# A change to a kernel

A Trainium2 kernel in Tile. Each change is traced through the code before it is run; then its result is given, and at the end why.

## The inputs

From the reference program:

~~~python
kernel_name = 'mk_adaln_d1_jaxref_r4_48d38d'
~~~

The reference program's inputs, by name, type and shape:

~~~text
L0_attn_x: float32 [4, 1024, 256]
L0_attn_w_qkv: float32 [768, 256]
L0_attn_b_qkv: float32 [768]
L0_attn_w_o: float32 [256, 256]
L0_attn_b_o: float32 [256]
L0_ffn_gate_weight: float32 [32, 256]
L0_ffn_e_score_correction_bias: float32 [32]
L0_ffn_experts_gate_up: float32 [32, 256, 256]
L0_ffn_experts_down: float32 [32, 256, 128]
L0_ffn_shared_gate_w: float32 [256, 256]
L0_ffn_shared_up_w: float32 [256, 256]
L0_ffn_shared_down_w: float32 [256, 256]
L0_c: float32 [4, 256]
L0_wmod: float32 [256, 1536]
~~~

## The kernel

This version passes the check below. Lines that stand in the diff are not repeated here, as marked.

~~~python
from contextlib import ExitStack
import concourse.bass as bass
import concourse.tile as tile
from concourse import mybir
# ... lines 5 to 10 stand in the diff
P = 128
B, S, D = 4, 1024, 256
H, HD = 16, 16
NG = H // 4
NT = B * S // P
TB = S // P
# ... lines 17 to 22 stand in the diff
TAKEN = 3.0e38
@with_exitstack
def kernel_body(
    ctx: ExitStack,
    tc: tile.TileContext,
    x: bass.AP,
    cT: bass.AP,
    wmod: bass.AP,
    wqT: bass.AP,
    wkT: bass.AP,
    wvT: bass.AP,
    bq: bass.AP,
    bk: bass.AP,
    bv: bass.AP,
    woT: bass.AP,
    bo: bass.AP,
    sel: bass.AP,
    gateT: bass.AP,
    ebias: bass.AP,
    guT: bass.AP,
    dnT: bass.AP,
    sguT: bass.AP,
    sdnT: bass.AP,
    out: bass.AP,
# ... lines 47 to 53 stand in the diff
    def pair(name):
        return ps2.tile([P, 2, 512], F32, tag="pair", name=name)
    def bank(name):
        return ps1.tile([P, 512], F32, tag="bank", name=name)
    x_sb = const.tile([P, NT, D], F32, name="x_sb")
    x_v = x.rearrange("(t p) d -> p t d", p=P)
    out_v = out.rearrange("(t p) d -> p t d", p=P)
    nc.sync.dma_start(out=x_sb[:, 0:TB, :], in_=x_v[:, 0:TB, :])
    ident = const.tile([P, P], F32, name="ident")
    make_identity(nc, ident)
    nhalf = const.tile([P, TB], F32, name="nhalf")
# ... lines 65 to 74 stand in the diff
            for s in list(steps):
                if next(s, s) is s:
                    steps.remove(s)
    lnp = ctx.enter_context(tc.tile_pool(name="lnp", bufs=2))
    attn = ExitStack()
    wp = attn.enter_context(tc.tile_pool(name="wp", bufs=1))
    wq_sb = wp.tile([P, KK, 4 * P], F32, name="wq_sb")
    wk_sb = wp.tile([P, KK, 4 * P], F32, name="wk_sb")
    wv_sb = wp.tile([P, KK, 4 * P], F32, name="wv_sb")
    wo_sb = wp.tile([P, 4, D], F32, name="wo_sb")
    bq_sb = wp.tile([P, NG], F32, name="bq_sb")
    bk_sb = wp.tile([P, NG], F32, name="bk_sb")
# ... lines 87 to 92 stand in the diff
        nc.scalar.dma_start(out=cT_sb, in_=cT)
        nc.scalar.dma_start(out=wmod_sb, in_=wmod)
        for dst, src in (
            (wq_sb, wqT), (wk_sb, wkT), (wv_sb, wvT), (bq_sb, bq), (bk_sb, bk),
            (bv_sb, bv.partition_broadcast(P)),
            (wo_sb, woT), (bo_sb, bo.partition_broadcast(P)), (sel_sb, sel),
        ):
            nc.scalar.dma_start(out=dst, in_=src)
        for b in range(1, B):
            nc.sync.dma_start(
                out=x_sb[:, b * TB : (b + 1) * TB, :], in_=x_v[:, b * TB : (b + 1) * TB, :]
# ... lines 104 to 110 stand in the diff
                    nc.tensor.matmul(
                        pm[:, j * B : (j + 1) * B],
                        wmod_sb[:, kk, part * D + j * P : part * D + (j + 1) * P],
                        sc[:, kk, :],
                        start=(kk == 0),
                        stop=(kk == KK - 1),
                    )
            pv = pm[:, : KK * B].rearrange("p (j b) -> p j b", b=B)
            if one:
# ... lines 120 to 158 stand in the diff
                    xn[:, i, :], x_sb[:, b * TB + t, :],
# ... lines 160 to 172 stand in the diff
    ap2 = attn.enter_context(tc.tile_pool(name="ap2", bufs=2))
    ap4 = attn.enter_context(tc.tile_pool(name="ap4", bufs=4))
    mxs = []
    for i in range(2):
        mx = wp.tile([P, TB, P], F32, name=f"mx_{i}")
        nc.gpsimd.memset(mx, 0.0)
        mxs.append(mx)
# ... lines 180 to 186 stand in the diff
            for kk in range(KK):
                nc.tensor.matmul(
                    pv, hT[b][:, kk, t * P : (t + 1) * P], wv_sb[:, kk, :],
                    start=(kk == 0), stop=(kk == KK - 1),
                )
            nc.vector.tensor_add(v_sb[b][:, t, :], pv, bv_sb)
            yield
    def project(n):
        b, hg = divmod(n, NG)
        qTs[n] = ap2.tile([P, S], F32, name=f"qT_{n}", tag="qT")
        kTs[n] = ap2.tile([P, S], F32, name=f"kT_{n}", tag="kT")
        for w in (wq_sb, wk_sb):
            for half in range(2):
                pq = bank(f"pq_{n}_{half}")
                for kk in range(KK):
                    nc.tensor.matmul(
                        pq, w[:, kk, hg * P : (hg + 1) * P],
                        hT[b][:, kk, half * 512 : (half + 1) * 512],
                        start=(kk == 0), stop=(kk == KK - 1),
                    )
                if w is wq_sb:
                    q_v = qTs[n].rearrange("p (j c a) -> p j c a", j=4, c=4)
                    nc.scalar.activation(
                        q_v[:, :, :, half * 32 : (half + 1) * 32],
                        pq.rearrange("p (a c j) -> p j c a", c=4, j=4),
                        AF.Identity, bias=bq_sb[:, hg : hg + 1],
                    )
                else:
                    nc.scalar.activation(
                        kTs[n][:, half * 512 : (half + 1) * 512], pq,
                        AF.Identity, bias=bk_sb[:, hg : hg + 1],
                    )
    def max_steps(n):
        qT, kT, mx = qTs[n], kTs[n], mxs[n % 2]
        part = ap2.tile([P, 2, TB, 4], F32, name=f"part_{n}", tag="part")
        for i in range(TB):
            for half in range(2):
                for g in (2, 3, 0, 1):
                    rows = slice(32 * g, 32 * g + 32)
                    s1 = bank(f"s1_{n}_{i}_{half}_{g}")
                    nc.tensor.matmul(
                        s1, qT[rows, i * P : (i + 1) * P],
                        kT[rows, half * 512 : (half + 1) * 512],
                        start=True, stop=True,
                    )
                    nc.vector.tensor_reduce(part[:, half, i, g : g + 1], s1, AX.X, ALU.max)
                    yield
        nc.vector.tensor_max(
            mx.rearrange("p i (g r) -> p i g r", r=32)[:, :, :, 0], part[:, 0], part[:, 1]
        )
    def take_off_maxima(n):
        qT, mx = qTs[n], mxs[n % 2]
        for half in range(2):
            pmx = bank(f"pmx_{n}_{half}")
            for i in range(4):
                nc.tensor.transpose(
                    pmx[:, i * P : (i + 1) * P], mx[:, half * 4 + i, :], ident
                )
            cols = slice(half * 512, (half + 1) * 512)
            nc.vector.tensor_sub(qT[:, cols], qT[:, cols], pmx)
    def attend_steps(n):
        qT, kT = qTs[n], kTs[n]
        oTs[n] = ap2.tile([P, 4, 4, 64], F32, name=f"oT_{n}", tag="oT")
        po = pair(f"po_{n}")
        behind = None
        for kc in range(TB):
            pTs = []
            for half in range(2):
                pT = ap4.tile([P, 4, 512], F32, name=f"pT_{n}_{kc}_{half}", tag="pT")
                pTs.append(pT)
                cols = slice(half * 512, (half + 1) * 512)
                for g in range(4):
                    rows = slice(32 * g, 32 * g + 32)
                    s2 = bank(f"s2_{n}_{kc}_{half}_{g}")
                    nc.tensor.matmul(
                        s2, kT[rows, kc * P : (kc + 1) * P], qT[rows, cols],
                        start=True, stop=True,
                    )
                    nc.scalar.activation(pT[:, g, :], s2, AF.Exp, scale=1.0 / HD**0.5)
                    yield
            if behind is not None:
                values(n, *behind, po)
            behind = (kc, pTs)
        values(n, *behind, po)
        ov = ap2.tile([P, 2, 512], F32, name=f"ov_{n}", tag="ov")
        nc.vector.tensor_copy(ov, po)
        pos[n] = ov
    def values(n, kc, pTs, po):
        b, hg = divmod(n, NG)
        for g in range(4):
            v0 = hg * P + 32 * g
            for j in range(4):
                nc.tensor.matmul(
                    po[32 * j : 32 * j + 32, g // 2, (g % 2) * 256 : (g % 2 + 1) * 256],
                    v_sb[b][:, kc, v0 : v0 + 32],
                    pTs[j // 2][:, g, (j % 2) * 256 : (j % 2 + 1) * 256],
                    start=(kc == 0 and g % 2 == 0), stop=(kc == TB - 1),
                    skip_group_check=True,
                )
    def normalize(n, pr):
        ov = pos[n][:, pr, :]
        pd = bank(f"pd_{n}_{pr}")
        nc.tensor.matmul(pd, sel_sb, ov, start=True, stop=True)
        rd = ap2.tile([P, 512], F32, name=f"rd_{n}_{pr}", tag="rd")
        nc.vector.reciprocal(rd, pd)
        nc.vector.tensor_mul(
            oTs[n][:, :, 2 * pr : 2 * pr + 2, :].rearrange("p c g a -> p g c a"),
            ov.rearrange("p (g c a) -> p g c a", g=2, c=4),
            rd.rearrange("p (g c a) -> p g c a", g=2, c=4),
        )
    def project_out(n):
        b, hg = divmod(n, NG)
        pp = bank(f"pp_{n}")
        for i in range(2):
            for c in range(4):
                nc.tensor.matmul(
                    pp[:, i * D : (i + 1) * D],
                    oTs[n][:, c, 2 * i : 2 * i + 2, :].rearrange("p g a -> p (g a)"),
                    wo_sb[:, c, :],
                    start=(c == 0), stop=(c == 3),
                )
        tmp = ap2.tile([P, 2, D], F32, name=f"tmp_{n}", tag="tmp")
        nc.vector.tensor_add(
            tmp, pp.rearrange("p (i d) -> p i d", d=D),
            bo_sb.unsqueeze(1).to_broadcast([P, 2, D]),
        )
        xs = x_sb[:, b * TB + 2 * hg : b * TB + 2 * hg + 2, :]
        for i in range(2):
            nc.gpsimd.tensor_mul(tmp[:, i, :], tmp[:, i, :], ga[:, b, :])
        nc.gpsimd.tensor_add(xs, xs, tmp)
    NU = B * NG
    run(prepare_steps(0))
    project(0)
    for n in range(NU + 1):
        parts = []
        if n > 0:
            parts.append(attend_steps(n - 1))
        if n < NU:
            parts.append(max_steps(n))
        if n % NG == NG - 1 and n + 1 < NU:
            parts.append(prepare_steps(n // NG + 1))
        run(*parts)
        if n > 0:
            normalize(n - 1, 0)
        if n + 1 < NU:
            project(n + 1)
        if n < NU:
            take_off_maxima(n)
        if n > 0:
            normalize(n - 1, 1)
# ... lines 337 to 474 stand in the diff
    def chunks(a):
        return a.reshape(KK, P, -1).transpose(1, 0, 2)
    qkv = f["L0_attn_w_qkv"].reshape(H, 3, HD, D)
    qkv_b = f["L0_attn_b_qkv"].reshape(H, 3, HD)
    w = np.zeros((3, H, 32, D), np.float32)
    w[:, :, 1 : 1 + HD] = qkv.transpose(1, 0, 2, 3)
    bias = np.zeros((3, H, 32), np.float32)
    bias[:, :, 1 : 1 + HD] = qkv_b.transpose(1, 0, 2)
    bias[1:, :, 0] = 1.0
    wo = np.zeros((4, 32, 4, D), np.float32)
    wo[:, 1 : 1 + HD] = f["L0_attn_w_o"].T.reshape(4, 4, HD, D).transpose(1, 2, 0, 3)
    sel = np.zeros((4, 32, 4, 32), np.float32)
    for g in range(4):
        sel[g, 0, g, :] = 1.0
    gu = f["L0_ffn_experts_gate_up"].transpose(0, 2, 1)
    sg, su = f["L0_ffn_shared_gate_w"], f["L0_ffn_shared_up_w"]
    sgu = np.stack([np.concatenate([sg[s], su[s]]).T for s in (slice(0, I), slice(I, 2 * I))])
    return {
        "x": f["L0_attn_x"].reshape(NT * P, D),
        "cT": chunks(f["L0_c"].T),
        "wmod": chunks(f["L0_wmod"]),
        "wqT": chunks(w[0].reshape(4 * P, D).T),
        "wkT": chunks(w[1].reshape(4 * P, D).T),
        "wvT": chunks(w[2].reshape(4 * P, D).T),
        "bq": bias[0].reshape(NG, P).T,
        "bk": bias[1].reshape(NG, P).T,
        "bv": bias[2].reshape(1, 4 * P),
        "woT": wo.reshape(P, 4, D),
        "bo": f["L0_attn_b_o"].reshape(1, D),
# ... lines 504 to 511 stand in the diff
def kernel(**inputs):
    import numpy as np
    import concourse.bacc as bacc
    from concourse.bass_utils import run_bass_kernel_spmd
    nc = bacc.Bacc("TRN2", target_bir_lowering=False, num_devices=1)
    arrays, args = {}, []
    for name, a in _layout(inputs).items():
        a = np.ascontiguousarray(a)
        arrays[f"in_{name}_dram"] = a
        args.append(
            nc.dram_tensor(
                f"in_{name}_dram", a.shape, mybir.dt.from_np(a.dtype), kind="ExternalInput"
            ).ap()
        )
    args.append(nc.dram_tensor("out_dram", (NT * P, D), F32, kind="ExternalOutput").ap())
    with tile.TileContext(nc) as tc:
        kernel_body(tc, *args)
    r = run_bass_kernel_spmd(nc, [arrays], core_ids=[0])
    return r.results[0]["out_dram"].reshape(B, S, D)
~~~

## The check

Each version is built for the chip and then run in the instruction-level simulator with its race detector on. The run must end, and the outputs must be finite and agree with the reference within bounds. A version can fail by a data race, a semaphore race, a deadlock, NaN or inf, wrong values, a read of memory that it has not written, or a refusal by the build. The simulator fills memory that was never written with NaN and refuses most reads of bytes that still belong to an earlier tile. Tile gives a tile its slot at its first write; tiles of one tag take their slots in the order in which the code first writes them, while other ready work may be reordered; a deadlock over slots is found when the kernel is built.

## Change 1, to the kernel above

~~~diff
--- before.py
+++ after.py
@@ -5,6 +5,7 @@
 from concourse.masks import make_identity
 from concourse._compat import with_exitstack
 F32 = mybir.dt.float32
+I32 = mybir.dt.int32
 AF = mybir.ActivationFunctionType
 ALU = mybir.AluOpType
 AX = mybir.AxisListType
@@ -17,6 +18,8 @@
 KK = D // P
 E, I, TOP_K, N_GROUP, TOPK_GROUP = 32, 128, 6, 8, 4
 GS = E // N_GROUP
+NBLK = (S * TOP_K + E * (P - 1)) // P + 1
+NBLK += NBLK % 2
 ROUTE_SCALE = 2.5
 EPS = 1e-5
 LOWEST = -3.0e38
@@ -47,7 +50,6 @@
 ):
     nc = tc.nc
     const = ctx.enter_context(tc.tile_pool(name="const", bufs=1))
-    wexp = ctx.enter_context(tc.tile_pool(name="wexp", bufs=3))
     psum = ExitStack()
     ps1 = psum.enter_context(tc.tile_pool(name="ps1", bufs=6, space=bass.MemoryType.PSUM))
     ps2 = psum.enter_context(tc.tile_pool(name="ps2", bufs=1, space=bass.MemoryType.PSUM))
@@ -65,10 +67,8 @@
     nc.gpsimd.memset(nhalf, -0.5)
     sa = const.tile([P, KK, B], F32, name="sa")
     ca1 = const.tile([P, KK, B], F32, name="ca1")
-    sb = const.tile([P, KK, B], F32, name="sb")
-    cb1 = const.tile([P, KK, B], F32, name="cb1")
-    ga = const.tile([P, B, D], F32, name="ga")
-    gb = const.tile([P, B, D], F32, name="gb")
+    dram = ctx.enter_context(tc.tile_pool(name="dram", bufs=2, space=bass.MemoryType.DRAM))
+    mod_rows = dram.tile([B, 4, D], F32, name="mod_rows", bufs=1)
     def run(*steps):
         steps = list(steps)
         while steps:
@@ -87,6 +87,7 @@
     bv_sb = wp.tile([P, 4 * P], F32, name="bv_sb")
     bo_sb = wp.tile([P, D], F32, name="bo_sb")
     sel_sb = wp.tile([P, P], F32, name="sel_sb")
+    ga = wp.tile([P, B, D], F32, name="ga")
     with tc.tile_pool(name="setup", bufs=1) as sp:
         cT_sb = sp.tile([P, KK, B], F32, name="cT_sb")
         wmod_sb = sp.tile([P, KK, 6 * D], F32, name="wmod_sb")
@@ -104,7 +105,7 @@
             )
         sc = sp.tile([P, KK, B], F32, name="sc")
         nc.scalar.activation(sc, cT_sb, AF.Silu)
-        for dst, part, one in ((sa, 0, 0), (ca1, 1, 1), (sb, 3, 0), (cb1, 4, 1)):
+        for dst, part, one in ((sa, 0, 0), (ca1, 1, 1)):
             pm = bank(f"pm_{part}")
             for j in range(KK):
                 for kk in range(KK):
@@ -120,39 +121,45 @@
                 nc.vector.tensor_scalar(dst, pv, 1.0, None, ALU.add)
             else:
                 nc.vector.tensor_copy(dst, pv)
-        scb = sp.tile([P, KK, B, P], F32, name="scb")
-        nc.vector.tensor_copy(scb, sc.unsqueeze(3).to_broadcast([P, KK, B, P]))
-        for dst, part in ((ga, 2), (gb, 5)):
-            for b in range(B):
-                pg = bank(f"pg_{part}_{b}")
-                for kk in range(KK):
-                    nc.tensor.matmul(
-                        pg[:, :D],
-                        scb[:, kk, b, :],
-                        wmod_sb[:, kk, part * D : (part + 1) * D],
-                        start=(kk == 0),
-                        stop=(kk == KK - 1),
-                    )
-                nc.vector.tensor_copy(dst[:, b, :], pg[:, :D])
-            sgn = sp.tile([P, B, D], F32, name=f"sgn_{part}", tag="sgn")
-            nc.vector.tensor_scalar(sgn, dst, 0.0, 2.0, ALU.is_ge, ALU.mult)
-            neg = sp.tile([P, B, D], F32, name=f"neg_{part}", tag="neg")
-            nc.vector.tensor_scalar(neg, dst, -1.0, 0.25, ALU.mult, ALU.max)
-            nc.vector.tensor_max(dst, dst, neg)
-            nc.vector.scalar_tensor_tensor(dst, sgn, -1.0, dst, ALU.add, ALU.mult)
-    def layernorm_T(b, scale1, shift, dst, base):
-        st = lnp.tile([P, TB, 6], F32, name=f"st_{base}_{b}", tag="st")
-        mv = lnp.tile([P, TB, 2], F32, name=f"mv_{base}_{b}", tag="mv")
+        rows = sp.tile([B, 4, D], F32, name="rows")
+        for half in range(2):
+            pg = bank(f"pg_{half}")
+            for kk in range(KK):
+                nc.tensor.matmul(
+                    pg[:B, :], sc[:, kk, :],
+                    wmod_sb[:, kk, (2 + 2 * half) * D : (4 + 2 * half) * D],
+                    start=(kk == 0), stop=(kk == KK - 1),
+                )
+            nc.vector.tensor_copy(
+                rows[:, 2 * half : 2 * half + 2, :], pg[:B, :].rearrange("p (j d) -> p j d", d=D)
+            )
+        nc.vector.tensor_scalar(rows[:, 2, :], rows[:, 2, :], 1.0, None, ALU.add)
+        for part in (0, 3):
+            row = rows[:, part, :]
+            sgn = sp.tile([B, D], F32, name=f"sgn_{part}", tag="sgn")
+            nc.vector.tensor_scalar(sgn, row, 0.0, 2.0, ALU.is_ge, ALU.mult)
+            neg = sp.tile([B, D], F32, name=f"neg_{part}", tag="neg")
+            nc.vector.tensor_scalar(neg, row, -1.0, 0.25, ALU.mult, ALU.max)
+            nc.vector.tensor_max(row, row, neg)
+            nc.vector.scalar_tensor_tensor(row, sgn, -1.0, row, ALU.add, ALU.mult)
+        nc.sync.dma_start(out=mod_rows[:, :, :], in_=rows)
+        nc.sync.dma_start(out=ga, in_=mod_rows[:, 0, :].partition_broadcast(P))
+    def statistics(b, name):
+        st = lnp.tile([P, TB, 6], F32, name=f"st_{name}_{b}", tag="st")
+        mv = lnp.tile([P, TB, 2], F32, name=f"mv_{name}_{b}", tag="mv")
         for t in range(TB):
             nc.vector.bn_stats(st[:, t, :], x_sb[:, b * TB + t, :])
             nc.vector.bn_aggr(mv[:, t, :], st[:, t, :])
-            yield
-        ve = lnp.tile([P, TB], F32, name=f"ve_{base}_{b}", tag="ve")
-        rstd = lnp.tile([P, TB], F32, name=f"rstd_{base}_{b}", tag="rstd")
+        ve = lnp.tile([P, TB], F32, name=f"ve_{name}_{b}", tag="ve")
+        rstd = lnp.tile([P, TB], F32, name=f"rstd_{name}_{b}", tag="rstd")
         nc.vector.tensor_scalar(ve, mv[:, :, 1], EPS, None, ALU.add)
         nc.gpsimd.tensor_tensor(rstd, ve, nhalf, ALU.pow)
+        return mv, rstd
+    def layernorm_T(b, scale1, shift, dst):
+        mv, rstd = statistics(b, "a")
+        yield
         for half in range(2):
-            xn = lnp.tile([P, 4, D], F32, name=f"xn_{base}_{b}_{half}", tag="xn")
+            xn = ap2.tile([P, 4, D], F32, name=f"xn_{b}_{half}", tag="xn")
             for i in range(4):
                 t = half * 4 + i
                 nc.vector.tensor_scalar(
@@ -160,13 +167,13 @@
                     mv[:, t, 0:1], rstd[:, t : t + 1], ALU.subtract, ALU.mult,
                 )
             for kk in range(KK):
-                pt = bank(f"pt_{base}_{b}_{half}_{kk}")
+                pt = bank(f"pt_{b}_{half}_{kk}")
                 for i in range(4):
                     nc.tensor.transpose(
                         pt[:, i * P : (i + 1) * P], xn[:, i, kk * P : (kk + 1) * P], ident
                     )
                 nc.vector.tensor_scalar(
-                    dst[:, kk, base + half * 512 : base + (half + 1) * 512], pt,
+                    dst[:, kk, half * 512 : (half + 1) * 512], pt,
                     scale1[:, kk, b : b + 1], shift[:, kk, b : b + 1], ALU.mult, ALU.add,
                 )
                 yield
@@ -180,7 +187,7 @@
     hT, v_sb, qTs, kTs, pos, oTs = {}, {}, {}, {}, {}, {}
     def prepare_steps(b):
         hT[b] = ap2.tile([P, KK, S], F32, name=f"hT_{b}", tag="hT")
-        yield from layernorm_T(b, ca1, sa, hT[b], 0)
+        yield from layernorm_T(b, ca1, sa, hT[b])
         v_sb[b] = ap2.tile([P, TB, 4 * P], F32, name=f"v_{b}", tag="v")
         for t in range(TB):
             pv = bank(f"pv_{b}_{t}")
@@ -337,138 +344,338 @@
             project_out(n - 1)
     attn.close()
     psum.close()
-    ps2 = ctx.enter_context(tc.tile_pool(name="ps2f", bufs=3, space=bass.MemoryType.PSUM))
-    ps1 = ctx.enter_context(tc.tile_pool(name="ps1f", bufs=2, space=bass.MemoryType.PSUM))
+    ps1 = ctx.enter_context(tc.tile_pool(name="ps1f", bufs=8, space=bass.MemoryType.PSUM))
     fp = ctx.enter_context(tc.tile_pool(name="fp", bufs=1))
+    f1 = ctx.enter_context(tc.tile_pool(name="f1", bufs=1))
     f2 = ctx.enter_context(tc.tile_pool(name="f2", bufs=2))
     f3 = ctx.enter_context(tc.tile_pool(name="f3", bufs=3))
-    h2T = fp.tile([P, KK, NT * P], F32, name="h2T")
-    acc = fp.tile([P, NT, D], F32, name="acc")
-    comb = fp.tile([P, NT, E], F32, name="comb")
+    f6 = ctx.enter_context(tc.tile_pool(name="f6", bufs=6))
     gate_sb = fp.tile([P, KK, E], F32, name="gate_sb")
     eb_sb = fp.tile([P, E], F32, name="eb_sb")
     nc.sync.dma_start(out=gate_sb, in_=gateT)
     nc.sync.dma_start(out=eb_sb, in_=ebias.partition_broadcast(P))
+    sw1 = fp.tile([P, 2, KK, 2 * I], F32, name="sw1")
+    sw2 = fp.tile([P, 2, D], F32, name="sw2")
+    nc.sync.dma_start(out=sw1, in_=sguT.rearrange("s p k i -> p s k i"))
+    nc.sync.dma_start(out=sw2, in_=sdnT.rearrange("s p d -> p s d"))
+    wgu = fp.tile([P, KK, E * 2 * I], F32, name="wgu")
+    wdn = fp.tile([P, E * D], F32, name="wdn")
+    ones = fp.tile([P, P], F32, name="ones")
+    nc.gpsimd.memset(ones, 1.0)
+    before = fp.tile([P, P], F32, name="before")
+    nc.gpsimd.affine_select(
+        before, ones, pattern=[[1, P]], compare_op=ALU.is_gt, fill=0.0, base=0,
+        channel_multiplier=-1,
+    )
+    upto = fp.tile([P, P], F32, name="upto")
+    nc.gpsimd.affine_select(
+        upto, ones, pattern=[[1, P]], compare_op=ALU.is_ge, fill=0.0, base=0,
+        channel_multiplier=-1,
+    )
+    going = fp.tile([P, E * TB], F32, name="going")
+    nc.gpsimd.memset(going, 1.0)
+    nc.gpsimd.memset(going.rearrange("p (e t) -> p e t", t=TB)[:, :, 0:1], 0.0)
+    steps = fp.tile([E, TB], F32, name="steps")
+    blocks = fp.tile([E, NBLK], F32, name="blocks")
+    nc.gpsimd.iota(
+        steps, pattern=[[P, TB]], base=0, channel_multiplier=0,
+        allow_small_or_imprecise_dtypes=True,
+    )
+    nc.gpsimd.iota(
+        blocks, pattern=[[1, NBLK]], base=0, channel_multiplier=0,
+        allow_small_or_imprecise_dtypes=True,
+    )
+    zero = fp.tile([P, D], F32, name="zero")
+    nc.gpsimd.memset(zero, 0.0)
+    xds = []
+    for i in range(2):
+        xd = dram.tile([NBLK * P, D], F32, name=f"xd_{i}", tag="xd")
+        rows = xd.rearrange("(n p r) d -> n p r d", p=P, r=8)
+        for n in range(NBLK // 8):
+            nc.sync.dma_start(out=rows[n], in_=zero.unsqueeze(1).to_broadcast([P, 8, D]))
+        xds.append(xd)
+    assert D == 2 * I
+    for q in range(4):
+        w = slice(q * E * D // 4, (q + 1) * E * D // 4)
+        for kk in range(KK):
+            nc.sync.dma_start(out=wgu[:, kk, w], in_=guT[:, kk, w])
+        nc.sync.dma_start(out=wdn[:, w], in_=dnT[:, w])
+    regs = [nc.tensor.alloc_register(f"expert_{i}") for i in range(4)]
+    mods, h2s, h2Ts, places, weights, numbers = {}, {}, {}, {}, {}, {}
+    def modulate(b):
+        mods[b] = f2.tile([P, 3, D], F32, name=f"mods_{b}", tag="mods")
+        nc.sync.dma_start(out=mods[b], in_=mod_rows[b, 1:4, :].partition_broadcast(P))
+        mv, rstd = statistics(b, "f")
+        h2 = f1.tile([P, TB, D], F32, name=f"h2_{b}", tag="h2")
+        h2T = f1.tile([P, KK, S], F32, name=f"h2T_{b}", tag="h2T")
+        for t in range(TB):
+            h = h2[:, t, :]
+            nc.vector.scalar_tensor_tensor(
+                h, x_sb[:, b * TB + t, :], mv[:, t, 0:1], mods[b][:, 1, :], ALU.subtract, ALU.mult
+            )
+            nc.vector.scalar_tensor_tensor(
+                h, h, rstd[:, t : t + 1], mods[b][:, 0, :], ALU.mult, ALU.add
+            )
+        for half in range(2):
+            for kk in range(KK):
+                pt = bank(f"pt2_{b}_{half}_{kk}")
+                for i in range(4):
+                    nc.tensor.transpose(
+                        pt[:, i * P : (i + 1) * P],
+                        h2[:, half * 4 + i, kk * P : (kk + 1) * P], ident,
+                    )
+                nc.scalar.copy(h2T[:, kk, half * 512 : (half + 1) * 512], pt)
+        h2s[b], h2Ts[b] = h2, h2T
     def route(b):
+        def temp(slot, *shape):
+            a, c = shape
+            t = f1.tile([P, TB * (E + 8)], F32, name=f"temp_{b}_{slot}", tag=f"temp{slot}")
+            return t[:, : a * c].rearrange("p (a c) -> p a c", c=c)
         pl = bank(f"pl_{b}")
         for t in range(TB):
-            tok = (b * TB + t) * P
             for kk in range(KK):
                 nc.tensor.matmul(
-                    pl[:, t * E : (t + 1) * E], h2T[:, kk, tok : tok + P], gate_sb[:, kk, :],
-                    start=(kk == 0), stop=(kk == KK - 1),
-                )
-        score = f2.tile([P, TB, E], F32, name=f"score_{b}", tag="score")
+                    pl[:, t * E : (t + 1) * E], h2Ts[b][:, kk, t * P : (t + 1) * P],
+                    gate_sb[:, kk, :], start=(kk == 0), stop=(kk == KK - 1),
+                )
+        score = temp(0, TB, E)
         nc.scalar.activation(
             score, pl[:, : TB * E].rearrange("p (t e) -> p t e", e=E), AF.Sigmoid
         )
-        sfc = f2.tile([P, TB, E], F32, name=f"sfc_{b}", tag="sfc")
+        sfc = temp(1, TB, E)
         nc.vector.tensor_add(sfc, score, eb_sb.unsqueeze(1).to_broadcast([P, TB, E]))
-        gsc = f2.tile([P, TB, N_GROUP + 4], F32, name=f"gsc_{b}", tag="gsc")
+        gsc = f1.tile([P, TB, N_GROUP + 4], F32, name=f"gsc_{b}", tag="gsc")
         nc.gpsimd.memset(gsc, LOWEST)
         nc.vector.tensor_reduce(
             gsc[:, :, :N_GROUP], sfc.rearrange("p t (g s) -> p t g s", s=GS), AX.X, ALU.max
         )
-        g8 = f2.tile([P, TB, 8], F32, name=f"g8_{b}", tag="g8")
+        g8 = f1.tile([P, TB, 8], F32, name=f"g8_{b}", tag="g8")
         for t in range(TB):
             nc.vector.max(g8[:, t, :], gsc[:, t, :])
         nc.vector.memset(g8[:, :, TOPK_GROUP:], LOWEST)
-        grep = f2.tile([P, TB, N_GROUP + 4], F32, name=f"grep_{b}", tag="grep")
+        grep = f1.tile([P, TB, N_GROUP + 4], F32, name=f"grep_{b}", tag="grep")
         for t in range(TB):
             nc.vector.match_replace(grep[:, t, :], g8[:, t, :], gsc[:, t, :], TAKEN)
-        gmask = f2.tile([P, TB, N_GROUP], F32, name=f"gmask_{b}", tag="gmask")
+        gmask = f1.tile([P, TB, N_GROUP], F32, name=f"gmask_{b}", tag="gmask")
         nc.vector.tensor_scalar(gmask, grep[:, :, :N_GROUP], TAKEN, None, ALU.is_ge)
-        msc = f2.tile([P, TB, E + 8], F32, name=f"msc_{b}", tag="msc")
+        msc = temp(2, TB, E + 8)
         nc.gpsimd.memset(msc, LOWEST)
-        mm = f2.tile([P, TB, E], F32, name=f"mm_{b}", tag="mm")
+        mm = temp(3, TB, E)
         nc.vector.tensor_mul(
             mm.rearrange("p t (g s) -> p t g s", s=GS),
             sfc.rearrange("p t (g s) -> p t g s", s=GS),
             gmask.unsqueeze(3).to_broadcast([P, TB, N_GROUP, GS]),
         )
         nc.vector.tensor_scalar(msc[:, :, :E], mm, 0.0, None, ALU.add)
-        m8 = f2.tile([P, TB, 8], F32, name=f"m8_{b}", tag="m8")
+        m8 = f1.tile([P, TB, 8], F32, name=f"m8_{b}", tag="m8")
         for t in range(TB):
             nc.vector.max(m8[:, t, :], msc[:, t, :])
         nc.vector.memset(m8[:, :, TOP_K:], LOWEST)
-        mrep = f2.tile([P, TB, E + 8], F32, name=f"mrep_{b}", tag="mrep")
+        mrep = temp(1, TB, E + 8)
         for t in range(TB):
             nc.vector.match_replace(mrep[:, t, :], m8[:, t, :], msc[:, t, :], TAKEN)
-        tw = f2.tile([P, TB, E], F32, name=f"tw_{b}", tag="tw")
-        nc.vector.scalar_tensor_tensor(tw, mrep[:, :, :E], TAKEN, score, ALU.is_ge, ALU.mult)
-        ws = f2.tile([P, TB], F32, name=f"ws_{b}", tag="ws")
-        nc.vector.tensor_reduce(ws, tw, AX.X, ALU.add)
+        chosen = temp(3, E, TB)
+        chosen_t = chosen.rearrange("p e t -> p t e")
+        nc.vector.tensor_scalar(chosen_t, mrep[:, :, :E], TAKEN, None, ALU.is_ge)
+        comb = temp(2, TB, E)
+        nc.vector.tensor_mul(comb, score, chosen_t)
+        ws = f1.tile([P, TB], F32, name=f"ws_{b}", tag="ws")
+        nc.vector.tensor_reduce(ws, comb, AX.X, ALU.add)
         nc.vector.tensor_scalar(ws, ws, 1e-20, None, ALU.add)
         nc.vector.reciprocal(ws, ws)
-        cv = comb[:, b * TB : (b + 1) * TB, :]
-        nc.vector.tensor_mul(cv, tw, ws.unsqueeze(2).to_broadcast([P, TB, E]))
-        nc.vector.tensor_scalar(cv, cv, ROUTE_SCALE, None, ALU.mult)
+        nc.vector.tensor_mul(comb, comb, ws.unsqueeze(2).to_broadcast([P, TB, E]))
+        nc.vector.tensor_scalar(comb, comb, ROUTE_SCALE, None, ALU.mult)
+        flat = chosen.rearrange("p e t -> p (e t)")
+        sums = temp(0, E, TB)
+        sums_f = sums.rearrange("p e t -> p (e t)")
+        nc.vector.tensor_tensor_scan(sums_f, going, flat, 0.0, ALU.mult, ALU.add)
+        earlier = temp(1, 1, E * TB)[:, 0, :]
+        nc.vector.tensor_sub(earlier, sums_f, flat)
+        pr = bank(f"pr_{b}")
+        nc.tensor.matmul(pr[:, : E * TB], ones, earlier, start=True, stop=False)
+        nc.tensor.matmul(pr[:, : E * TB], before, flat, start=False, stop=True)
+        pc = bank(f"pc_{b}")
+        nc.tensor.matmul(pc[:E, 0:1], sums[:, :, TB - 1], ones[:, 0:1], start=True, stop=True)
+        count = f1.tile([E, 1], F32, name=f"count_{b}", tag="count")
+        nc.vector.tensor_copy(count, pc[:E, 0:1])
+        above = f1.tile([E, TB], F32, name=f"above_{b}", tag="above")
+        nc.vector.tensor_scalar(above, steps, count, None, ALU.is_lt)
+        need = f1.tile([E, P], F32, name=f"need_{b}", tag="need")
+        nc.vector.tensor_reduce(need[:, 0:1], above, AX.X, ALU.add)
+        nc.vector.tensor_scalar(need, ones[:E, :], need[:, 0:1], None, ALU.mult)
+        pb = bank(f"pb_{b}")
+        nc.tensor.matmul(pb[:, :E], need, before[:E, :E], start=True, stop=True)
+        nc.tensor.matmul(pb[:E, E : E + 1], upto[:E, :E], need[:, 0:1], start=True, stop=True)
+        base = f1.tile([P, E], F32, name=f"base_{b}", tag="base")
+        nc.vector.tensor_scalar(base, pb[:, :E], float(P), 1.0, ALU.mult, ALU.add)
+        end = f1.tile([E, 1], F32, name=f"end_{b}", tag="end")
+        nc.vector.tensor_copy(end, pb[:E, E : E + 1])
+        past = f1.tile([E, NBLK], F32, name=f"past_{b}", tag="past")
+        nc.vector.tensor_scalar(past, blocks, end, None, ALU.is_ge)
+        pe = bank(f"pe_{b}")
+        nc.tensor.matmul(pe[0:1, :NBLK], ones[:E, 0:1], past, start=True, stop=True)
+        number = f2.tile([1, NBLK], I32, name=f"number_{b}", tag="number")
+        nc.vector.tensor_scalar(
+            number, pe[0:1, :NBLK], float(E - 1), float(2 * I), ALU.min, ALU.mult
+        )
+        numbers[b] = number
+        place = temp(0, E, TB)
+        nc.vector.tensor_add(
+            place, pr[:, : E * TB].rearrange("p (e t) -> p e t", t=TB),
+            base.unsqueeze(2).to_broadcast([P, E, TB]),
+        )
+        nc.vector.tensor_mul(place, place, chosen)
+        p8 = f1.tile([P, TB, 8], F32, name=f"p8_{b}", tag="p8")
+        for t in range(TB):
+            nc.vector.max(p8[:, t, :], place[:, :, t])
+        pi = f2.tile([P, TB, 8], I32, name=f"pi_{b}", tag="pi")
+        nc.vector.tensor_scalar(pi, p8, -1.0, 0.0, ALU.add, ALU.max)
+        wk = f2.tile([P, TB, 8], F32, name=f"wk_{b}", tag="wk")
+        for k in range(TOP_K):
+            is_k = temp(1, TB, E)
+            nc.vector.tensor_tensor(
+                is_k, place.rearrange("p e t -> p t e"),
+                p8[:, :, k : k + 1].to_broadcast([P, TB, E]), ALU.is_equal,
+            )
+            nc.vector.tensor_mul(is_k, is_k, comb)
+            nc.vector.tensor_reduce(wk[:, :, k], is_k, AX.X, ALU.add)
+        places[b], weights[b] = pi, wk
+    def scatter(b):
+        if b >= 2:
+            xds.append(dram.tile([NBLK * P, D], F32, name=f"xd_{b}", tag="xd"))
+        for t in range(TB):
+            for k in range(TOP_K):
+                nc.gpsimd.indirect_dma_start(
+                    out=xds[b][:, :],
+                    out_offset=bass.IndirectOffsetOnAxis(ap=places[b][:, t, k : k + 1], axis=0),
+                    in_=h2s[b][:, t, :], in_offset=None,
+                )
+    def shared_steps(b):
+        for nb in range(4):
+            cols = slice(nb * 256, (nb + 1) * 256)
+            acts = []
+            for s in range(2):
+                gu = bank(f"gu_{b}_{nb}_{s}").rearrange("p (j r) -> p j r", j=2)
+                for j in range(2):
+                    for kk in range(KK):
+                        nc.tensor.matmul(
+                            gu[:, j, :], sw1[:, s, kk, j * I : (j + 1) * I], h2Ts[b][:, kk, cols],
+                            start=(kk == 0), stop=(kk == KK - 1),
+                        )
+                sg = f2.tile([P, 256], F32, name=f"ssg_{b}_{nb}_{s}", tag="sg")
+                nc.scalar.activation(sg, gu[:, 0, :], AF.Silu)
+                a = f2.tile([P, 256], F32, name=f"sa_{b}_{nb}_{s}", tag=f"sact{s}")
+                nc.vector.tensor_mul(a, sg, gu[:, 1, :])
+                acts.append(a)
+                yield
+            pn = bank(f"pn_{b}_{nb}")
+            for j in range(2):
+                for s in range(2):
+                    nc.tensor.matmul(
+                        pn[:, j * D : (j + 1) * D], acts[s][:, j * P : (j + 1) * P],
+                        sw2[:, s, :], start=(s == 0), stop=(s == 1),
+                    )
+            t = b * TB + nb * 2
+            so = f1.tile([P, 2, D], F32, name=f"so_{b}_{nb}", tag="so")
+            nc.vector.tensor_mul(
+                so, pn.rearrange("p (j d) -> p j d", d=D),
+                mods[b][:, 2, :].unsqueeze(1).to_broadcast([P, 2, D]),
+            )
+            nc.vector.tensor_add(x_sb[:, t : t + 2, :], x_sb[:, t : t + 2, :], so)
+            yield
+    def expert_steps(b):
+        xv = xds[b].rearrange("(n j p) d -> n p j d", p=P, j=2)
+        yds[b] = dram.tile([NBLK * P, D], F32, name=f"yd_{b}", tag="yd")
+        yv = yds[b].rearrange("(n j p) d -> n p j d", p=P, j=2)
+        n_pairs = NBLK // 2
+        xT, aT, ex = {}, {}, {}
+        def turn(n):
+            xg = f3.tile([P, 2, D], F32, name=f"xg_{b}_{n}", tag="xg")
+            nc.sync.dma_start(out=xg, in_=xv[n])
+            pt = bank(f"px_{b}_{n}").rearrange("p (k j r) -> p k j r", k=KK, j=2)
+            for j in range(2):
+                for kk in range(KK):
+                    nc.tensor.transpose(pt[:, kk, j, :], xg[:, j, kk * P : (kk + 1) * P], ident)
+            xT[n] = f3.tile([P, KK, 2, P], F32, name=f"xT_{b}_{n}", tag="xT")
+            nc.vector.tensor_copy(xT[n], pt)
+        def up(n):
+            ex[n] = []
+            for j in range(2):
+                reg = regs[2 * (n % 2) + j]
+                nc.tensor.reg_load(reg, numbers[b][0:1, 2 * n + j : 2 * n + j + 1])
+                ex[n].append(nc.tensor.snap(reg, min_val=0, max_val=(E - 1) * 2 * I))
+            pg = bank(f"pg_{b}_{n}").rearrange("p (j i) -> p j i", j=2)
+            for j in range(2):
+                for kk in range(KK):
+                    nc.tensor.matmul(
+                        pg[:, j, :], xT[n][:, kk, j, :],
+                        wgu[:, kk, bass.ds(ex[n][j], 2 * I)],
+                        start=(kk == 0), stop=(kk == KK - 1),
+                    )
+            sg = f2.tile([P, 2, I], F32, name=f"sg_{b}_{n}", tag="sg")
+            nc.scalar.activation(sg, pg[:, :, :I], AF.Silu)
+            a = f2.tile([P, 2, I], F32, name=f"a_{b}_{n}", tag="a")
+            nc.vector.tensor_mul(a, sg, pg[:, :, I:])
+            return a
+        def turn_back(n, a):
+            pt = bank(f"pa_{b}_{n}")
+            for j in range(2):
+                nc.tensor.transpose(pt[:, j * P : (j + 1) * P], a[:, j, :], ident)
+            aT[n] = f2.tile([P, 2, P], F32, name=f"aT_{b}_{n}", tag="aT")
+            nc.vector.tensor_copy(aT[n], pt[:, : 2 * P].rearrange("p (j r) -> p j r", j=2))
+        def down(n):
+            py = bank(f"py_{b}_{n}").rearrange("p (j d) -> p j d", j=2)
+            for j in range(2):
+                nc.tensor.matmul(
+                    py[:, j, :], aT[n][:, j, :], wdn[:, bass.ds(ex[n][j], D)],
+                    start=True, stop=True,
+                )
+            y = f2.tile([P, 2, D], F32, name=f"y_{b}_{n}", tag="y")
+            nc.scalar.copy(y, py)
+            nc.sync.dma_start(out=yv[n], in_=y)
+        turn(0)
+        turn(1)
+        for n in range(n_pairs + 1):
+            a = up(n) if n < n_pairs else None
+            if n + 2 < n_pairs:
+                turn(n + 2)
+            if n > 0:
+                down(n - 1)
+            if n < n_pairs:
+                turn_back(n, a)
+            yield
+    def combine(b):
+        for t in range(TB):
+            acc = f2.tile([P, D], F32, name=f"acc_{b}_{t}", tag="acc")
+            for k in range(TOP_K):
+                yk = f6.tile([P, D], F32, name=f"yk_{b}_{t}_{k}", tag="yk")
+                nc.gpsimd.indirect_dma_start(
+                    out=yk, out_offset=None, in_=yds[b][:, :],
+                    in_offset=bass.IndirectOffsetOnAxis(ap=places[b][:, t, k : k + 1], axis=0),
+                )
+                w = weights[b][:, t, k : k + 1]
+                if k == 0:
+                    nc.vector.tensor_scalar(acc, yk, w, None, ALU.mult)
+                else:
+                    nc.vector.scalar_tensor_tensor(acc, yk, w, acc, ALU.mult, ALU.add)
+            nc.vector.tensor_mul(acc, acc, mods[b][:, 2, :])
+            xs = x_sb[:, b * TB + t, :]
+            nc.vector.tensor_add(xs, xs, acc)
+            nc.sync.dma_start(out=out_v[:, b * TB + t, :], in_=xs)
+    yds = {}
+    for b in range(2):
+        modulate(b)
+        route(b)
+        scatter(b)
+        run(shared_steps(b))
     for b in range(B):
-        run(layernorm_T(b, cb1, sb, h2T, b * S))
-        route(b)
-    NB = NT // 4
-    wts = {}
-    def weights(e):
-        w1 = wexp.tile([P, KK, 2 * I], F32, name=f"w1_{e}", tag="w1")
-        w2 = wexp.tile([P, D], F32, name=f"w2_{e}", tag="w2")
-        nc.sync.dma_start(out=w1, in_=guT[e] if e >= 0 else sguT[e + 2])
-        nc.sync.dma_start(out=w2, in_=dnT[e] if e >= 0 else sdnT[e + 2])
-        wts[e] = (w1, w2)
-    def up(e, nb):
-        w1 = wts[e][0]
-        gu = pair(f"gu_{e}_{nb}")
-        for j in range(2):
-            for kk in range(KK):
-                nc.tensor.matmul(
-                    gu[:, j, :], w1[:, kk, j * I : (j + 1) * I],
-                    h2T[:, kk, nb * 512 : (nb + 1) * 512],
-                    start=(kk == 0), stop=(kk == KK - 1),
-                )
-        sg = f3.tile([P, 512], F32, name=f"sg_{e}_{nb}", tag="sg")
-        nc.scalar.activation(sg, gu[:, 0, :], AF.Silu)
-        a = f3.tile([P, 512], F32, name=f"a_{e}_{nb}", tag="a")
-        nc.vector.tensor_mul(a, sg, gu[:, 1, :])
-        return a
-    def down(e, nb, a):
-        w2 = wts[e][1]
-        b = nb * 4 // TB
-        for half in range(2):
-            pn = bank(f"pn_{e}_{nb}_{half}")
-            for j in range(2):
-                i = half * 2 + j
-                t = nb * 4 + i
-                pj = pn[:, j * D : (j + 1) * D]
-                nc.tensor.matmul(pj, a[:, i * P : (i + 1) * P], w2, start=True, stop=True)
-                if e >= 0:
-                    nc.vector.scalar_tensor_tensor(
-                        acc[:, t, :], pj, comb[:, t, e : e + 1], acc[:, t, :],
-                        ALU.mult, ALU.add,
-                    )
-            t = nb * 4 + half * 2
-            both = acc[:, t : t + 2, :].rearrange("p t d -> p (t d)")
-            if e == -2:
-                nc.scalar.copy(both, pn)
-            elif e == -1:
-                nc.vector.tensor_add(both, both, pn)
-            elif e == E - 1:
-                for j in range(2):
-                    nc.gpsimd.tensor_mul(acc[:, t + j, :], acc[:, t + j, :], gb[:, b, :])
-                nc.gpsimd.tensor_add(
-                    x_sb[:, t : t + 2, :], x_sb[:, t : t + 2, :], acc[:, t : t + 2, :]
-                )
-                nc.sync.dma_start(out=out_v[:, t : t + 2, :], in_=x_sb[:, t : t + 2, :])
-    weights(-2)
-    weights(-1)
-    behind = None
-    for e in range(-2, E):
-        if e + 2 < E:
-            weights(e + 2)
-        for nb in range(NB):
-            a = up(e, nb)
-            if behind is not None:
-                down(*behind)
-            behind = (e, nb, a)
-    down(*behind)
+        run(expert_steps(b))
+        if b + 2 < B:
+            modulate(b + 2)
+            route(b + 2)
+            scatter(b + 2)
+            run(shared_steps(b + 2))
+        combine(b)
 def _layout(i):
     import numpy as np
     f = {k: np.asarray(v) for k, v in i.items()}
@@ -504,8 +711,8 @@
         "sel": sel.reshape(P, P),
         "gateT": chunks(f["L0_ffn_gate_weight"].T),
         "ebias": f["L0_ffn_e_score_correction_bias"].reshape(1, E),
-        "guT": gu.reshape(E, KK, P, 2 * I).transpose(0, 2, 1, 3),
-        "dnT": f["L0_ffn_experts_down"].transpose(0, 2, 1),
+        "guT": gu.reshape(E, KK, P, 2 * I).transpose(2, 1, 0, 3).reshape(P, KK, -1),
+        "dnT": f["L0_ffn_experts_down"].transpose(2, 0, 1).reshape(I, -1),
         "sguT": sgu.reshape(2, KK, P, 2 * I).transpose(0, 2, 1, 3),
         "sdnT": f["L0_ffn_shared_down_w"].T.reshape(2, I, D),
     }
~~~

### Trace

1. Hunks in order.
 - `I32` and `NBLK` are new.
 - Pool `wexp` goes; `sb`, `cb1` and `gb` go; `ga` moves to `wp`.
 - A DRAM pool (bufs=2) is added with `mod_rows` (bufs=1).
 - Setup builds `rows` [4,4,256] and sends it through DRAM.
 - `layernorm_T` is split off `statistics`; `xn` moves to `ap2`.
 - The FFN becomes routed: resident `wgu` and `wdn`, scatter to `xd`, blocks of 128 rows with register-picked weights, `yd`, gather. PSUM is 8 x "bank".
 - `_layout` reorders `guT` and `dnT`.

2. Modulation rows. Half 0 takes columns 2D:4D, half 1 takes 4D:6D, so rows 0..3 are parts 2, 3, 4, 5. Row 2 gets +1 (old `cb1`), and rows 0 and 3 get the gate clamp (old `ga`, `gb`). `mod_rows[b, 1:4, :]` gives 0=shift, 1=scale+1, 2=gate. `modulate` computes (x-mean)*mods1, then *rstd + mods0, the old formula. `pg[:B, :]` is 4 x 512 fp32, one bank. The DRAM write and the broadcast reads go through one pool tile, so Tile places the completion wait. `ap2` exists before the first `prepare_steps` runs.

3. SBUF after `attn.close()`, per partition in bytes.
 - const: 32768+512+32+32+32 = 33376. lnp: 2*(192+64+32+32) = 640.
 - fp: 256+128+4096+2048+65536+32768+1536+1024+32+320+1024 = 108768.
 - f1: 16384+5120+384+256+384+256+256+32*4+512+128+320+256+2048 = 26432 (the four 32s are ws, count, above, end).
 - f2: 2*(3072+320+256+256+6*1024+2048) = 24192.
 - f3: 3*4096 = 12288. f6: 6144.
 - Sum: 211840, against about 208 KiB. It fits with about 1,000 to spare. The attention phase lost `wexp`, `gb` and `scb`, and gained little.

4. PSUM. `bank` closes over `ps1`, rebound to the 8-slot pool: 8 banks of 2 KiB. Groups sharing a bank (`pl`, `gu`, `pg`, `pb`, `pn`, `py`) run one after the other, each closed before the next `start`. The Trainium skill's PSUM page says `first_mm` clears bits, not data, so the finished `pb[:, :E]` survives the second start. `pr` is start, then accumulate on the same region.

5. Routing arithmetic. NBLK = (6144+4064)//128+1 = 80, even. The sum of ceil(c/128) is at most 79. `going` is 0 at t=0 of each expert, so the scan restarts and `earlier` is exclusive over t. `before[p,j]` is 1 for j>p, so `pr` counts earlier tiles plus earlier partitions. `above` counts 128t<count: 128 gives 1, 129 gives 2, 1024 gives 8. `base` = 128*exclusive+1. `past` sums the experts whose end <= n, which is the block's expert, capped at 31, times 256. `place` is positive only where chosen, at most 10240, exact in fp32. `p8` has six positive values; `pi` subtracts 1. `is_equal` recovers each weight for k<6.

6. Temp slots, bufs=1.
 - temp0: score, sums, place. Score's last reader is the `comb` product, before sums; sums' readers are `earlier` and the `pc` matmul, before place.
 - temp1: sfc, mrep, earlier, six `is_k`; each predecessor's last reader precedes the next first write.
 - temp2: msc, comb. temp3: mm, chosen. Nothing reads an old occupant. In `need = ones*need[:,0:1]` column 0 is rewritten with its own value.

7. Does `route(2)` starve? `mods_2` and `pi_2` need the slots of `mods_0` and `pi_0`, whose last readers are in `combine(0)`, later in the code. Does anything in `combine(0)` wait on batch 2? It reads `yd_0`, `pi_0`, `wk_0`, `mods_0` and x_sb tiles 0..7, and allocates only `acc` and `yk`, tags that no other function uses. It uses no PSUM. `shared_steps(2)` touches x_sb tiles 16..23, disjoint. Scheduling sees the whole graph at context exit, so ready `combine(0)` work can pass the blocked `mods_2` DMA. `expert_steps(1)` waits in tag order for the `sg` of `shared_steps(2)`, which waits for `combine(0)`, which waits for expert 0: a chain with no loop. The same holds for batches 1 and 3; for b=2, 3 there is no further modulate. This relies on x_sb dependencies going by range; a coarse tracker would close a cycle.

8. DRAM padding. `rows` has 10 chunks of 1024 rows, all zeroed for xd_0 and xd_1. Are xd_2 and xd_3 covered? They are only scattered into, 6144 of 10240 rows; `xv[n]` reads all. The other rows hold finite older activations. Their products land in `yd` rows that no `pi` names, so values are unhurt and no NaN arises. The indirect DMA names `xds[b][:, :]` whole as its output, so the tile counts as written at build. Whether the simulator's stale-tile refusal reaches DRAM bytes is not shown; this is the weak spot.

9. Scatter and gather. Each scatter has 128 distinct destinations, so the DMA page's warning on repeated indices is not met. The 48 scatters name the same whole output, so Tile orders them; the zero fill is ordered likewise. Every `yd` block 0..79 is written before the gathers, which depend on the whole tensor. Offsets are int32 [P,1].

10. Registers. `up(n)` loads regs 2*(n%2)+j, and `down(n-1)` uses the values snapped from the other pair. n=0: regs 0,1; n=1: 2,3, then down(0) on the values snapped from 0,1; n=2 reloads 0,1 after down(0). n=39 loads 2,3; the last trip is only down(39). In program order no live value is overwritten. Offsets are at most 7936, plus 256 = 8192, within both tensors. Layouts match: guT is P,KK,(E 2I); dnT is I,(E D).

11. Operand rules. No gpsimd instruction touches PSUM. `tensor_mul(a, sg, pg)` and `tensor_add(place, pr, base)` take one PSUM input each. Transposes are fp32 into fp32 banks. `number` goes to SBUF as int32.

12. Weighing. Space, arithmetic, slots and registers close. The riskiest new access is the `xv[n]` read of unzeroed padding in xd_2, closed by values never gathered and by the whole-tensor scatter output; behind it stands the slot wait of step 7, closed by `combine` using only its own tags. The forecast is a pass, with a stale read in DRAM as the main alternative.

Verdict before the run: it passes the check (chance of passing: 70 in 100).

### Result

The version produced NaN or inf.

~~~text
NonfiniteError: xd_2_12548 has 22272 nan elements, 33.984375%
~~~

## Trying a fix

The message gives 22272 NaN elements, 33.984375% of the checked access. That makes 65536 elements, 256 rows of D = 256: one `xv[n]` read in `turn`. The NaN part equals 87 rows. `route` rounds each expert up to blocks of 128, so 6144 scattered rows leave 4096 of the 10240 in `xd` unwritten. The change zeroes only `xd_0` and `xd_1`; `scatter` makes `xd_2` and `xd_3` unfilled. Step 8 supposed that finite rows of the old occupant remain, but the unwritten rows of `xd_2` read as NaN. A whole-tensor output in the scatter does not write them. A repair must zero each new tile before its scatters. `scatter` does this, and serves `xd_3` also. `yd` needs no fill: its 40 pairs are all written.

~~~diff
--- before.py
+++ after.py
@@ -544,4 +544,7 @@
         if b >= 2:
             xds.append(dram.tile([NBLK * P, D], F32, name=f"xd_{b}", tag="xd"))
+            rows = xds[b].rearrange("(n p r) d -> n p r d", p=P, r=8)
+            for n in range(NBLK // 8):
+                nc.sync.dma_start(out=rows[n], in_=zero.unsqueeze(1).to_broadcast([P, 8, D]))
         for t in range(TB):
             for k in range(TOP_K):
~~~

Ten fills of 1024 rows cover all 10240 rows of `xd_2` and of `xd_3`; Tile orders them before the scatters, as for the first two tiles. `zero` stays live in `fp`, so SBUF gains only a longer use, no bytes. The fills depend on nothing that stands later in the code, so no loop arises. The main risk is a wrong value in the later batches or in `combine` that the NaN hid. Chance of passing: 84 in 100.

The patched version passed the check.

The run confirms that zeroing the new tiles removes the NaN and that no wrong value hid behind it; the patched version was not run on a chip. The patch gives the padding rows of `xd_2` and `xd_3` a value that the simulator counts as written. By the code it changes no gathered value on a chip, so long as the padding rows and their products are finite there without it. "A repair must zero each new tile" was too strict: a fill with another finite value would also do, so long as its products stay finite, since no `pi` names the rows that they yield. In batches 2 and 3 the scatters also wait for ten fills. "one `xv[n]` read in `turn`" is inferred from the size; the message names no instruction.

## Why change 1 failed

The deciding rule is in the check's text: memory never written is NaN. The result shows that it applies to `xd_2` although `xd_0` and `xd_1` were zeroed. Before the change, the dense FFN wrote all of `h2T` and ran every expert over it, so there was no padding.

On a chip (not run) only the checker objects, by the code, so long as the padding rows of `xd_2` and their products are finite. Nothing in the code writes those rows. Each padding row yields only its own `yd` row, which no `pi` names.

The trace in hindsight. Step 8 went wrong. It found the place, counting "6144 of 10240 rows; `xv[n]` reads all", but closed it with "The other rows hold finite older activations" and "no NaN arises". Nothing had written those rows of the new tile. It assumed without checking that a new tile of the same tag holds the old tile's bytes, then left the stale-tile question as "not shown" and spoke only of a refusal. In the code, `range(2)` on the zeroing loop and `if b >= 2` on a fresh `dram.tile` marked the gap.

"The tile counts as written at build" concerns dependencies, not bytes; 48 scatters of 128 rows cannot write 10240 rows. Step 12 closed the read with "values never gathered" and the same whole-tensor scatter output; neither writes the padding rows that `xv[n]` loads. The byte sum of step 3, NBLK = 80 in step 5 and the register pairs of step 10 agree with the code on recount.

To carry over. When a pool tile is written only in part and read beyond that part, count what is written under that tile's own name; the initialisation of an earlier tile of the same tag does not carry over. Finite bytes of an earlier tile do not count for most reads in the simulator.
